# A change to a kernel

A Trainium2 kernel in Tile for eight cores. Each change is traced through the code before it is run; then its result is given, and at the end why.

## The inputs

From the reference program:

~~~python
kernel_name = 'mk_recurrent_d1_jaxref_r4_d0d26a'
~~~

The reference program's inputs, by name, type and shape, before any split over the cores:

~~~text
L0_attn_x: bfloat16 [16, 512, 256]
L0_attn_v_w: bfloat16 [256, 256]
L0_attn_v_b: bfloat16 [256]
L0_attn_out_w: bfloat16 [256, 256]
L0_attn_out_b: bfloat16 [256]
L0_attn_qmod_w: bfloat16 [256, 16]
L0_attn_qmod_b: bfloat16 [16]
L0_attn_kmod_w: bfloat16 [256, 16]
L0_attn_kmod_b: bfloat16 [16]
L0_attn_gate_w: bfloat16 [256, 256]
L0_attn_gate_b: bfloat16 [256]
L0_attn_mod_w: bfloat16 [256, 128]
L0_attn_mod_b: bfloat16 [128]
L0_attn_mod_basis: bfloat16 [8, 16, 16]
L0_attn_freqs: bfloat16 [16, 16, 8, 2]
L0_attn_amps: bfloat16 [16, 16, 8]
L0_attn_phases: bfloat16 [16, 16, 8]
L0_attn_cq_w: bfloat16 [256, 128]
L0_attn_ck_w: bfloat16 [256, 128]
L0_attn_ffn_w1: bfloat16 [256, 1024]
L0_attn_ffn_b1: bfloat16 [1024]
L0_attn_ffn_w2: bfloat16 [1024, 256]
L0_attn_ffn_b2: bfloat16 [256]
L0_attn_ln1_g: bfloat16 [256]
L0_attn_ln1_b: bfloat16 [256]
L0_attn_ln2_g: bfloat16 [256]
L0_attn_ln2_b: bfloat16 [256]
L0_ffn_w_gate: bfloat16 [704, 256]
L0_ffn_w_up: bfloat16 [704, 256]
L0_ffn_w_down: bfloat16 [256, 704]
~~~

## The kernel

This version passes the check below.

~~~python
import math
import numpy as np
import concourse.bass as bass
from concourse import mybir
from concourse.replica_groups import get_cc_xor_peer_info
F32 = mybir.dt.float32
F16 = mybir.dt.float16
BF = mybir.dt.bfloat16
A = mybir.AluOpType
AF = mybir.ActivationFunctionType
AX = mybir.AxisListType
PSUM = bass.MemoryType.PSUM
ALL = ("core_a", "core_b", "hbm")
GROUPS = [list(range(8))]
S, D, H, HD, M, CR = 512, 256, 16, 16, 16, 8
NI = 704
EPS = 1e-5
BIG = float(2**22)
MASKED = -60000.0
QK_SCALE = 0.15 / math.sqrt(8.0)
def input_shard_spec():
    return {
        "L0_attn_x": (ALL, None, None),
        "L0_attn_freqs": (ALL, None, None, None),
        "L0_attn_amps": (ALL, None, None),
        "L0_attn_phases": (ALL, None, None),
        "L0_ffn_w_gate": (ALL, None),
        "L0_ffn_w_up": (ALL, None),
        "L0_ffn_w_down": (ALL, None),
    }
def kernel(tc, ins, outs):
    nc = tc.nc
    V, G, ACT, PE = nc.vector, nc.gpsimd, nc.scalar, nc.tensor
    I = {k.replace("L0_attn_", "").replace("L0_", ""): v for k, v in ins.items()}
    out = outs[0]
    pos = np.arange(S, dtype=np.float64)
    p2 = np.sign(pos) * np.sqrt(pos + 1e-6) / math.sqrt(S)
    win = np.exp(-(pos**2) / (2.0 * (S / 4.0) ** 2))
    tab = np.stack([pos / S / (2 * math.pi), p2 / (2 * math.pi), 1.5 * win]).astype(np.float32)
    tab_d = nc.inline_tensor(tab.reshape(1, 3 * S), name="postab")
    gvec_d = nc.dram_tensor("gvec", [32, 640], F16)
    with (
        tc.tile_pool(name="cst", bufs=1) as cst,
        tc.tile_pool(name="wk", bufs=2) as wk,
        tc.tile_pool(name="ov", bufs=1) as ov,
        tc.tile_pool(name="ov2", bufs=1) as ov2,
        tc.tile_pool(name="ov3", bufs=1) as ov3,
        tc.tile_pool(name="ps", bufs=2, space=PSUM) as ps,
    ):
        def mm(shape, dt=F32, name="mm"):
            return ps.tile(shape, dt, name=name, tag="mm", bufs=1)
        def mb(shape, dt=F32, name="mb"):
            return ps.tile(shape, dt, name=name, tag="sc", bufs=6)
        rank = nc.sync.partition_id()
        xin = cst.tile([128, 8, D], BF, name="xin")
        xsrc = I["x"][:].flatten_outer_dims().rearrange("(t p) d -> p t d", p=128)
        tab_s = ov.tile([128, 2, S], F32, name="tab_s", offset=9216)
        tab_w = cst.tile([32, S], F32, name="tab_w")
        fr = cst.tile([128, 2, 2], BF, name="fr")
        amp = cst.tile([128, 2], BF, name="amp")
        ph = cst.tile([128, 2], BF, name="ph")
        wraw = ov2.tile([128, 768], BF, name="wraw", offset=0)
        V.memset(wraw[:], 0.0)
        nc.scalar.dma_start(out=fr[:], in_=I["freqs"][:].rearrange("h m w c -> (m w) h c"))
        nc.sync.dma_start(out=xin[:, 0:4, :], in_=xsrc[:, 0:4, :])
        nc.scalar.dma_start(out=ph[:], in_=I["phases"][:].rearrange("h m w -> (m w) h"))
        nc.sync.dma_start(out=xin[:, 4:8, :], in_=xsrc[:, 4:8, :])
        nc.gpsimd.dma_start(
            out=tab_s[:].rearrange("p a b -> p (a b)"), in_=tab_d[:, 0 : 2 * S].partition_broadcast(128)[:, 0, :]
        )
        nc.scalar.dma_start(out=wraw[0:88, 0:256], in_=I["ffn_w_gate"][:])
        nc.sync.dma_start(out=wraw[0:88, 256:512], in_=I["ffn_w_up"][:])
        for j in range(3):
            n = 256 if j < 2 else 192
            (nc.gpsimd if j == 2 else nc.scalar).dma_start(out=wraw[32 * j : 32 * j + 32, 512 : 512 + n], in_=I["ffn_w_down"][:][:, 256 * j : 256 * j + n])
        nc.gpsimd.dma_start(out=amp[:], in_=I["amps"][:].rearrange("h m w -> (m w) h"))
        def load_chunks(name, nch, n):
            t = cst.tile([128, nch, n], BF, name=name + "_s", tag="t_" + name)
            nc.sync.dma_start(out=t[:], in_=I[name][:].rearrange("(c p) n -> p c n", p=128))
            return t
        def load_row(name, n):
            t = cst.tile([1, n], BF, name=name + "_r")
            nc.sync.dma_start(out=t[:], in_=I[name][:].unsqueeze(0))
            return t
        mod_w = load_chunks("mod_w", 2, 128)
        mod_b = load_row("mod_b", 128)
        gate_w = load_chunks("gate_w", 2, 256)
        gate_b = load_row("gate_b", 256)
        basr = cst.tile([128, 256], BF, name="basr")
        nc.sync.dma_start(out=basr[:], in_=I["mod_basis"][:].rearrange("r h m -> r (h m)").partition_broadcast(16))
        cq_w = load_chunks("cq_w", 2, 128)
        ck_w = load_chunks("ck_w", 2, 128)
        qm_w = load_chunks("qmod_w", 2, 16)
        km_w = load_chunks("kmod_w", 2, 16)
        qm_b = load_row("qmod_b", 16)
        km_b = load_row("kmod_b", 16)
        nc.sync.dma_start(out=tab_w[:], in_=tab_d[:, 2 * S :].partition_broadcast(32)[:, 0, :])
        v_w = load_chunks("v_w", 2, 256)
        v_b = load_row("v_b", 256)
        out_wp = cst.tile([128, 4, 256], BF, name="out_wp")
        def late_loads():
            g2bc = cst.tile([128, 256], BF, name="g2bc")
            b2bc = cst.tile([128, 256], BF, name="b2bc")
            nc.sync.dma_start(out=g2bc[:], in_=I["ln2_g"][:].unsqueeze(0).partition_broadcast(128)[:, 0, :])
            nc.sync.dma_start(out=b2bc[:], in_=I["ln2_b"][:].unsqueeze(0).partition_broadcast(128)[:, 0, :])
            for hh in range(4):
                src = I["out_w"][:].rearrange("(g h d) n -> h d g n", h=4, d=16)[hh]
                for half in range(2):
                    nc.sync.dma_start(out=out_wp[32 * hh + 16 * half : 32 * hh + 16 * half + 16, :, :], in_=src)
            return [g2bc, b2bc, load_chunks("out_w", 2, 256), load_row("out_b", 256), load_row("ln1_g", 256), load_row("ln1_b", 256),
                    load_row("ffn_b1", 1024), load_row("ffn_b2", 256), load_chunks("ffn_w1", 2, 1024), load_chunks("ffn_w2", 8, 256)]
        ACT.preload_act_table(AF.Silu)
        ident = cst.tile([128, 128], F16, name="ident")
        flip = cst.tile([128, 128], F16, name="flip")
        m8 = cst.tile([128, 16], F16, name="m8")
        ampbd = cst.tile([128, 2, 2, 16], F16, name="ampbd")
        kmask = cst.tile([32, 8, 16], F16, name="kmask")
        baug = cst.tile([1, 2, 16, 32], F16, name="baug")
        vaug = cst.tile([128, 8, 16, 32], F16, name="vaug")
        hq = cst.tile([128, 4, 768], F16, name="hq")
        waug = cst.tile([128, 2, 2, 16, 32], F16, name="waug", tag="t_waug")
        ones = cst.tile([1, 128], F16, name="ones")
        inv512 = cst.tile([128, 1], F16, name="inv512")
        mhalf = cst.tile([128, 8], F32, name="mhalf")
        gv = cst.tile([32, 640], F16, name="gv")
        eps = cst.tile([128, 1], F32, name="eps")
        V.memset(eps[:], EPS)
        V.memset(mhalf[:], -0.5)
        V.memset(inv512[:], 1.0 / 512)
        V.memset(ones[:], 1.0)
        V.memset(gv[:, 0:128], MASKED)
        V.memset(gv[:, 638:640], MASKED)
        V.memset(baug[:], 0.0)
        V.memset(waug[:], 0.0)
        G.memset(ident[:], 0.0)
        G.memset(flip[:], 0.0)
        G.memset(m8[:], 1.0)
        G.memset(kmask[:], 1.0)
        G.affine_select(out=ident[:], in_=ident[:], compare_op=A.not_equal, fill=1.0, base=0, pattern=[[-1, 128]], channel_multiplier=1)
        G.affine_select(out=m8[:], in_=m8[:], compare_op=A.is_ge, fill=0.0, base=0, pattern=[[-8, 16]], channel_multiplier=1)
        G.affine_select(out=flip[:], in_=flip[:], compare_op=A.not_equal, fill=1.0, base=-127, pattern=[[1, 128]], channel_multiplier=1)
        G.affine_select(out=m8[:], in_=m8[:], compare_op=A.is_ge, fill=0.0, base=7, pattern=[[8, 16]], channel_multiplier=-1)
        G.memset(ampbd[:], 0.0)
        def rstd(var, n, name):
            rs = wk.tile([128, n], F32, name="rs" + name)
            G.tensor_scalar(out=rs[:], in0=var, scalar1=EPS, scalar2=None, op0=A.add)
            G.tensor_tensor(out=rs[:], in0=rs[:], in1=mhalf[:, 0:n], op=A.pow)
            return rs
        def rstd_act(var, n, name):
            rs = wk.tile([128, n], F32, name="rs" + name)
            ACT.activation(rs[:], var, AF.Sqrt, bias=eps[:])
            V.reciprocal(out=rs[:], in_=rs[:])
            return rs
        def stats(srcs, name, rstd=rstd):
            mv = wk.tile([128, len(srcs), 2], F32, name="mv" + name)
            for i, s in enumerate(srcs):
                st = wk.tile([128, 6], F32, name="st" + name, bufs=4)
                V.bn_stats(out=st[:], in_=s)
                V.bn_aggr(out=mv[:, i, :], in_=st[:])
            return mv, rstd(mv[:, :, 1], len(srcs), name)
        class Quant:
            def __init__(self, src, dst, y, m, nsc):
                self.src, self.dst, self.y, self.m, self.nsc, self.ri = src, dst, y, m, nsc[:, 0], nsc[:, 1]
                P, N = src.shape
                self.blk = lambda ap: ap.rearrange("p (a b) -> p a b", b=16)
                self.wide = lambda ap: ap.unsqueeze(2).to_broadcast([P, ap.shape[1], 16])
            def scale(self):
                self.scale1()
                self.scale2()
            def scale1(self):
                first = V.tensor_reduce(out=self.nsc, in_=self.blk(self.src), axis=AX.X, op=A.max, apply_absolute_value=True)
                V.tensor_scalar(out=self.nsc, in0=self.nsc, scalar1=-(1.0 + 3e-7) / 6.0, scalar2=-1e-12, op0=A.mult, op1=A.min)
                V.reciprocal(out=self.ri, in_=self.nsc)
                return first
            def scale2(self, eng=V):
                eng.tensor_tensor(out=self.blk(self.y), in0=self.blk(self.src), in1=self.wide(self.ri), op=A.mult)
                ACT.activation(self.m, self.y, AF.Abs, scale=BIG)
            def grid(self):
                for _ in range(2):
                    V.scalar_tensor_tensor(out=self.y, in0=self.m, scalar=1.5 * BIG, in1=self.y, op0=A.max, op1=A.subtract)
            def back(self, eng=G):
                eng.tensor_tensor(out=self.blk(self.dst), in0=self.blk(self.y), in1=self.wide(self.nsc), op=A.mult)
        def transpose_group(src_fn, dst, n_t, evac, alloc=mb):
            tp = alloc([128, 2, 128 * n_t], F16)
            for i in range(n_t):
                for c in range(2):
                    PE.transpose(tp[:, c, 128 * i : 128 * i + 128], src_fn(i, c), ident[:])
            evac(dst, tp[:])
        vcopy = lambda o, i: V.tensor_copy(out=o, in_=i)
        acopy = lambda o, i: ACT.copy(o, i)
        xn32 = ov2.tile([128, 8, D], F32, name="xn32", offset=16384)
        xn16 = cst.tile([128, 8, D], F16, name="xn16")
        xnT = cst.tile([128, 2, 1024], F16, name="xnT", tag="t_xnT")
        xqT = cst.tile([128, 2, 1024], F16, name="xqT", tag="t_xqT")
        xq = cst.tile([128, 8, D], F16, name="xq", tag="t_xq")
        mxs = [ov2.tile([128, 1024], F32, name=f"mx{b}", offset=24576 + 4096 * b) for b in range(2)]
        scx = cst.tile([128, 2, 2, 64], F32, name="scx")
        wq = ov2.tile([128, 768], F16, name="wq", offset=1536)
        yw = ov.tile([128, 768], F32, name="yw", offset=0)
        mw = ov.tile([128, 768], F32, name="mw", offset=3072)
        scw = cst.tile([128, 2, 48], F32, name="scw")
        wmine = cst.tile([128, 544], F16, name="wmine")
        kmine = cst.tile([32, S], F16, name="kmine")
        kmall = ov2.tile([32, 8, S], F16, name="kmall", offset=8192)
        wall = cst.tile([128, 8, 544], F16, name="wall")
        phs = cst.tile([128, 2], F32, name="phs")
        f32c = cst.tile([128, 2, 2], F32, name="f32c")
        amp32 = cst.tile([128, 2], F32, name="amp32")
        sins = ov3.tile([128, 2, S], F16, name="sins", offset=0)
        poolT = cst.tile([128, 2, 2], F16, name="poolT")
        MAGIC = 1.5 * 2**23
        x8 = lambda ap, b: ap[:, 4 * b : 4 * b + 4, :].rearrange("p t d -> p (t d)")
        qx = [Quant(x8(xn32[:], b), x8(xq[:], b), x8(xn32[:], b), mxs[b][:], scx[:, b]) for b in range(2)]
        qw = Quant(wraw[:], wq[:], yw[:], mw[:], scw[:])
        def ln0_stats(b):
            mv, rs = stats([xin[:, 4 * b + i, :] for i in range(4)], "0")
            nb = wk.tile([128, 4], F32, name="nb0")
            G.tensor_tensor(out=nb[:], in0=mv[:, :, 0], in1=rs[:], op=A.mult)
            G.tensor_scalar(out=nb[:], in0=nb[:], scalar1=-1.0, scalar2=None, op0=A.mult)
            return rs, nb
        def ln0(b, rs, nb):
            for i in range(4):
                t = 4 * b + i
                ACT.activation(xn32[:, t, :], xin[:, t, :], AF.Identity, scale=rs[:, i : i + 1], bias=nb[:, i : i + 1])
            G.tensor_copy(out=xn16[:, 4 * b : 4 * b + 4, :], in_=xn32[:, 4 * b : 4 * b + 4, :])
        def xn_transposes(b):
            transpose_group(lambda i, c: xn16[:, 4 * b + i, 128 * c : 128 * c + 128], xnT[:, :, 512 * b : 512 * b + 512], 4, acopy)
            for c in range(2):
                for i in range(4):
                    PE.matmul(pps[:, c, b : b + 1], xn16[:, 4 * b + i, 128 * c : 128 * c + 128], inv512[:], start=i == 0, stop=i == 3)
        def xq_transposes(b):
            transpose_group(lambda i, c: xq[:, 4 * b + i, 128 * c : 128 * c + 128], xqT[:, :, 512 * b : 512 * b + 512], 4, acopy)
        def sin(hh):
            ua = ov.tile([128, S], F32, name=f"ua{hh}", offset=13312 + 4096 * hh)
            ub = ov.tile([128, S], F32, name=f"ub{hh}", offset=15360 + 4096 * hh)
            V.tensor_scalar(out=ua[:], in0=tab_s[:, 1, :], scalar1=f32c[:, hh, 1:2], scalar2=phs[:, hh : hh + 1], op0=A.mult, op1=A.add)
            V.scalar_tensor_tensor(out=ua[:], in0=tab_s[:, 0, :], scalar=f32c[:, hh, 0:1], in1=ua[:], op0=A.mult, op1=A.add)
            V.tensor_scalar(out=ub[:], in0=ua[:], scalar1=MAGIC, scalar2=-MAGIC, op0=A.add, op1=A.add)
            V.tensor_tensor(out=ua[:], in0=ua[:], in1=ub[:], op=A.subtract)
            ACT.activation(sins[:, hh, :], ua[:], AF.Sin, scale=6.283185)
        def weight_transposes():
            wtp = mb([128, 352], F16)
            for half in range(2):
                for c in range(2):
                    o = half * 176 + c * 88
                    PE.transpose(wtp[:, o : o + 88], wq[0:88, half * 256 + c * 128 : half * 256 + c * 128 + 128], ident[0:88, 0:88])
            acopy(wmine[:, 0:352], wtp[:])
            wtd = [mb([128, 64], F16), mb([128, 64], F16), mm([128, 64], F16)]
            for j in range(3):
                for k in range(2):
                    PE.transpose(
                        wtd[j][:, 32 * k : 32 * k + 32],
                        wq[32 * j : 32 * j + 32, 512 + 128 * k : 640 + 128 * k],
                        ident[32 * j : 32 * j + 32, 32 * j : 32 * j + 32],
                        tile_position=(32 * j, 0),
                    )
                acopy(wmine[:, 352 + 64 * j : 416 + 64 * j], wtd[j][:])
        one1 = ones[0:1, 0:1]
        bcol = cst.tile([128, 8], F32, name="bcol")
        qk = cst.tile([128, 2, 2, 4, S], F16, name="qk")
        def projection_weights(z):
            for c in range(2):
                w = (cq_w, ck_w)[z][:, c, :].rearrange("p (h r) -> p h r", r=8)
                if z:
                    G.tensor_copy(out=waug[:, 1, c, :, 0:8], in_=w)
                else:
                    G.tensor_scalar(out=waug[:, 0, c, :, 0:8], in0=w, scalar1=QK_SCALE, scalar2=None, op0=A.mult)
                G.tensor_copy(out=waug[:, z, c, :, 8 + z], in_=(qm_w, km_w)[z][:, c, :])
            G.tensor_copy(out=baug[:, z, :, 8 + z], in_=(qm_b, km_b)[z][:])
            G.memset(baug[:, z, :, 9 - z], 1.0)
        def bias_columns(bcp, z):
            for g in range(4):
                PE.matmul(bcp[:, 4 * z + g : 4 * z + g + 1], baug[:, z, 4 * g : 4 * g + 4, :].rearrange("p a b -> p (a b)"), one1, start=True, stop=True)
        def project(b, z, gs):
            for g in gs:
                pj = mb([128, S])
                for c in range(2):
                    PE.matmul(pj[:], waug[:, z, c, 4 * g : 4 * g + 4, :].rearrange("p a b -> p (a b)"), xnT[:, c, 512 * b : 512 * b + 512], start=c == 0, stop=c == 1)
                ACT.activation(qk[:, z, b, g, :], pj[:], AF.Identity, bias=bcol[:, 4 * z + g : 4 * z + g + 1])
        def values(b):
            for t in (4 * b, 4 * b + 2):
                vp = mb([128, 2, D])
                for k in range(2):
                    for c in range(2):
                        PE.matmul(vp[:, k, :], xnT[:, c, 128 * (t + k) : 128 * (t + k) + 128], v_w[:, c, :], start=c == 0, stop=c == 1)
                acopy(vaug[:, t : t + 2, :, 0:16], vp[:].rearrange("p i (h d) -> p i h d", d=16))
        hbuf = ov.tile([128, 8, NI], F32, name="hbuf", offset=0)
        gated = [None]
        LATER = mybir.DependencyInfo(mybir.DependencyClass.NoSync, mybir.DependencyReason.DATA)
        def after_gates(inst):
            tc.add_manual_dep(inst.ins, gated[0].ins.name, LATER, reason="issue order")
        def gate_up(t):
            for half in range(2):
                gu = [mb([128, 352]) for _ in range(2)]
                for z in range(2):
                    for c in range(2):
                        PE.matmul(
                            gu[z][:],
                            xqT[:, c, 128 * t : 128 * t + 128],
                            wall[:, 4 * half : 4 * half + 4, 176 * z + 88 * c : 176 * z + 88 * c + 88],
                            start=c == 0,
                            stop=c == 1,
                        )
                sg = wk.tile([128, 352], F32, name="sg")
                ACT.activation(sg[:], gu[0][:], AF.Silu)
                gated[0] = V.tensor_tensor(out=hbuf[:, t, 352 * half : 352 * half + 352], in0=sg[:], in1=gu[1][:], op=A.mult)
        G.memset(hq[:, :, NI:], 0.0)
        def down_quant(t):
            mh = wk.tile([128, NI], F32, name="mh")
            sch = wk.tile([128, 2, 44], F32, name="sch")
            return Quant(hbuf[:, t, :], hq[:, t % 4, 0:NI], hbuf[:, t, :], mh[:], sch[:])
        quants = {t: down_quant(t) for t in range(3)}
        basbd = cst.tile([128, 16, 16], F16, name="basbd")
        modT = cst.tile([128, 2], F16, name="modT")
        gmx = cst.tile([2, 16], F32, name="gmx")
        gex = cst.tile([2, 16, 16], F32, name="gex")
        gde = cst.tile([2, 16, 16], F32, name="gde")
        wts = cst.tile([2, 16, 16], F16, name="wts")
        klhs = cst.tile([32, 8, 2, 16], F16, name="klhs")
        kth = ov3.tile([32, S], F32, name="kth", offset=2048)
        gt = {}
        def gating1():
            V.tensor_copy(out=poolT[:], in_=pps[:])
            gt["m"] = mps = mm([128, 2])
            for c in range(2):
                PE.matmul(mps[:], mod_w[:, c, :], poolT[:, c, :], start=c == 0, stop=False)
            PE.matmul(mps[:], mod_b[:], ones[0:1, 0:2], start=False, stop=True)
        def gating2():
            V.tensor_copy(out=modT[:], in_=gt["m"][:])
            gt["g"] = gps = mm([2, 256])
            for c in range(2):
                PE.matmul(gps[:], poolT[:, c, :], gate_w[:, c, :], start=c == 0, stop=False)
            PE.matmul(gps[:], ones[0:1, 0:2], gate_b[:], start=False, stop=False)
            PE.matmul(gps[:], modT[:], basbd[:].rearrange("p a b -> p (a b)"), start=False, stop=True)
        def gating3():
            gview = gt["g"][:].rearrange("p (h m) -> p h m", m=16)
            V.tensor_reduce(out=gmx[:], in_=gview, axis=AX.X, op=A.max)
            V.tensor_tensor(out=gex[:], in0=gview, in1=gmx[:].unsqueeze(2).to_broadcast([2, 16, 16]), op=A.subtract)
            ACT.activation(gex[:], gex[:], AF.Tanh, scale=0.5)
        def gating4():
            V.tensor_scalar(out=gde[:], in0=gex[:], scalar1=-1.0, scalar2=1.0, op0=A.mult, op1=A.add)
            V.reciprocal(out=gde[:], in_=gde[:])
            V.scalar_tensor_tensor(out=gex[:], in0=gex[:], scalar=1.0, in1=gde[:], op0=A.add, op1=A.mult)
            V.tensor_reduce(out=gmx[:], in_=gex[:], axis=AX.X, op=A.add)
            V.reciprocal(out=gmx[:], in_=gmx[:])
            V.tensor_tensor(out=wts[:], in0=gex[:], in1=gmx[:].unsqueeze(2).to_broadcast([2, 16, 16]), op=A.mult)
        def gating5():
            wtp2 = mm([32, 8, 2], F16)
            wflat = wts[:].rearrange("p a b -> p (a b)")
            for r in range(8):
                PE.transpose(wtp2[:, r, :], wflat[:, 32 * r : 32 * r + 32], ident[0:2, 0:2])
            V.tensor_tensor(
                out=klhs[:],
                in0=wtp2[:].unsqueeze(3).to_broadcast([32, 8, 2, 16]),
                in1=kmask[:].unsqueeze(2).to_broadcast([32, 8, 2, 16]),
                op=A.mult,
            )
        def kernel_values():
            kn = mm([32, S])
            for r in range(8):
                PE.matmul(kn[:], klhs[:, r, :, :].rearrange("p a b -> p (a b)"), kmall[:, r, :], start=r == 0, stop=r == 7)
            ACT.activation(kth[:], kn[:], AF.Tanh, scale=3.0)
            V.scalar_tensor_tensor(out=gv[:, 127:639], in0=kth[:], scalar=1.0, in1=tab_w[:], op0=A.add, op1=A.mult)
            nc.sync.dma_start(out=gvec_d[:], in_=gv[:])
        g2bc, b2bc, out_w, out_b, g1_r, be1_r, b1_r, b2_r, w1, w2 = late_loads()
        g2h = cst.tile([128, D], F32, name="g2h")
        b2h = cst.tile([128, D], F32, name="b2h")
        g1c = cst.tile([128, 2], F32, name="g1c")
        be1c = cst.tile([128, 2], F16, name="be1c")
        w1s = cst.tile([128, 2, 1024], F16, name="w1s")
        diag = cst.tile([128, 2, 128], F16, name="diag")
        b1c = cst.tile([128, 8], F32, name="b1c")
        vbc = cst.tile([128, 2], F16, name="vbc")
        ob_r = cst.tile([1, D], F16, name="ob_r")
        zb_r = cst.tile([1, D], F16, name="zb_r")
        def dense_parameters():
            G.tensor_scalar(out=g2h[:], in0=g2bc[:], scalar1=0.5, scalar2=None, op0=A.mult)
            G.tensor_scalar(out=b2h[:], in0=b2bc[:], scalar1=0.5, scalar2=None, op0=A.mult)
            cols = mm([128, 4])
            for c in range(2):
                PE.matmul(cols[:, c : c + 1], g1_r[:, 128 * c : 128 * c + 128], one1, start=True, stop=True)
                PE.matmul(cols[:, 2 + c : 3 + c], be1_r[:, 128 * c : 128 * c + 128], one1, start=True, stop=True)
            V.tensor_copy(out=g1c[:], in_=cols[:, 0:2])
            V.tensor_copy(out=be1c[:], in_=cols[:, 2:4])
            for c in range(2):
                V.tensor_scalar(out=w1s[:, c, :], in0=w1[:, c, :], scalar1=g1c[:, c : c + 1], scalar2=None, op0=A.mult)
                V.tensor_scalar(out=diag[:, c, :], in0=ident[:], scalar1=g1c[:, c : c + 1], scalar2=None, op0=A.mult)
            b1p = mm([128, 8])
            for f in range(8):
                for c in range(2):
                    PE.matmul(b1p[:, f : f + 1], w1[:, c, 128 * f : 128 * f + 128], be1c[:, c : c + 1], start=c == 0, stop=False)
                PE.matmul(b1p[:, f : f + 1], b1_r[:, 128 * f : 128 * f + 128], one1, start=False, stop=True)
            V.tensor_copy(out=b1c[:], in_=b1p[:])
            vbp = mm([128, 2])
            for c in range(2):
                PE.matmul(vbp[:, c : c + 1], v_b[:, 128 * c : 128 * c + 128], one1, start=True, stop=True)
            V.tensor_copy(out=vbc[:], in_=vbp[:])
            obp = mm([1, D])
            for c in range(2):
                PE.matmul(obp[:], vbc[:, c : c + 1], out_w[:, c, :], start=c == 0, stop=False)
            PE.matmul(obp[:], one1, out_b[:], start=False, stop=True)
            V.tensor_copy(out=ob_r[:], in_=obp[:])
            G.tensor_tensor(out=zb_r[:], in0=be1_r[:], in1=b2_r[:], op=A.add)
        pps = ps.tile([128, 2, 2], F32, name="pps", tag="cx", bufs=1)
        ET = mybir.EngineType
        with tc.manual_schedule(engines={ET.Pool, ET.DVE, ET.Activation, ET.PE}):
            l0 = ln0_stats(0)
            V.tensor_scalar(out=phs[:], in0=ph[:], scalar1=1.0 / (2 * math.pi), scalar2=None, op0=A.mult)
            V.tensor_copy(out=f32c[:], in_=fr[:])
            l1 = ln0_stats(1)
            ln0(0, *l0)
            qw.scale()
            projection_weights(1)
            xn_transposes(0)
            ln0(1, *l1)
            qx[0].scale1()
            qw.grid()
            qw.back()
            qx[0].scale2()
            bcp = mm([128, 8])
            bias_columns(bcp, 1)
            V.tensor_copy(out=bcol[:, 4:8], in_=bcp[:, 4:8])
            project(0, 1, (0, 1))
            weight_transposes()
            with tc.collective(replica_groups=GROUPS, shared_outs=[kmall[:], wall[:]], sems=2) as cc:
                cc.remote_dma_broadcast_einops(wall[:], wmine[:], remote_sem=cc.sems[1], repeat="R p f -> S p R f")
                G.tensor_tensor(out=basbd[:], in0=basr[:].rearrange("p (h m) -> p h m", m=16), in1=m8[:].unsqueeze(2).to_broadcast([128, 16, 16]), op=A.mult)
                projection_weights(0)
                xn_transposes(1)
                sin(0)
                project(0, 1, (2, 3))
                qx[1].scale1()
                gating1()
                qx[0].grid()
                qx[0].back()
                bcq = mm([128, 8])
                bias_columns(bcq, 0)
                gating2()
                V.tensor_copy(out=bcol[:, 0:4], in_=bcq[:, 0:4])
                project(0, 0, (0, 1))
                qx[1].scale2()
                V.tensor_copy(out=amp32[:], in_=amp[:])
                for hh in range(2):
                    V.tensor_scalar(out=ampbd[:, hh, hh, :], in0=m8[:], scalar1=amp32[:, hh : hh + 1], scalar2=None, op0=A.mult)
                gating3()
                project(0, 0, (2, 3))
                sin(1)
                gating4()
                xq_transposes(0)
                project(1, 1, (0, 1))
                kps = mm([32, S])
                for hh in range(2):
                    PE.matmul(kps[:], ampbd[:, hh, :, :].rearrange("p a b -> p (a b)"), sins[:, hh, :], start=hh == 0, stop=hh == 1)
                acopy(kmine[:], kps[:])
                cc.remote_dma_broadcast_einops(kmall[:], kmine[:], remote_sem=cc.sems[0], repeat="R p f -> S p R f")
                cc.wait_inc(cc.sems[0], 16, acquire=[kmall[:]])
                cc.wait_inc(cc.sems[1], 16, acquire=[wall[:]])
            G.affine_select(out=kmask[:], in_=kmask[:], compare_op=A.is_ge, fill=0.0, base=0, pattern=[[32, 8], [-16, 16]], channel_multiplier=1)
            G.affine_select(out=kmask[:], in_=kmask[:], compare_op=A.is_ge, fill=0.0, base=15, pattern=[[-32, 8], [16, 16]], channel_multiplier=-1)
            gate_up(0)
            qx[1].grid()
            qx[1].back()
            gate_up(1)
            gating5()
            gate_up(2)
            kernel_values()
            gate_up(3)
            xq_transposes(1)
            project(1, 1, (2, 3))
            quants[0].scale()
            gate_up(4)
            values(0)
            quants[0].grid()
            quants[0].back()
            gate_up(5)
            project(1, 0, (0, 1))
            quants[1].scale()
            gate_up(6)
            quants[1].grid()
            quants[1].back()
            gate_up(7)
            project(1, 0, (2, 3))
            quants[2].scale()
            values(1)
            quants[2].grid()
            quants[2].back()
            G.memset(vaug[:, :, :, 16:32], 1.0)
            dense_parameters()
        toep = [ov2.tile([128, 16, S], F16, name=f"toep{b}", offset=16384 * b) for b in range(2)]
        for q in range(8):
            base = gvec_d[:]
            src = bass.AP(tensor=base.tensor, offset=base.offset + 4 * q * 640, ap=[[1, 128], [640, 4], [1, S]])
            nc.sync.dma_start(out=toep[q // 4][:, 4 * (q % 4) : 4 * (q % 4) + 4, :], in_=src)
        ub = cst.tile([128, 8, D], F16, name="ub16")
        wb = cst.tile([128, 8, D], F16, name="wb16")
        hqTs = {}
        def down_transposes(t):
            tp = ps.tile([128, 6, 128], F16, name="dt", tag="cx", bufs=1)
            for k in range(6):
                PE.transpose(tp[:, k, :], hq[:, t % 4, 128 * k : 128 * k + 128], ident[:])
            hqTs[t] = wk.tile([128, 6, 128], F16, name="hqT")
            V.tensor_copy(out=hqTs[t][:], in_=tp[:])
        def down_matmul(t):
            dp = mm([128, D])
            for k in range(6):
                PE.matmul(dp[:], hqTs[t][:, k, :], wall[:, :, 352 + 32 * k : 384 + 32 * k], start=k == 0, stop=k == 5)
            th = wk.tile([128, D], F32, name="th")
            ACT.activation(th[:], dp[:], AF.Tanh, scale=0.5)
            s2 = wk.tile([128, D], F32, name="s2")
            V.scalar_tensor_tensor(out=s2[:], in0=th[:], scalar=1.0, in1=dp[:], op0=A.add, op1=A.mult)
            G.tensor_tensor(out=ub[:, t, :], in0=s2[:], in1=g2h[:], op=A.mult)
            G.tensor_tensor(out=s2[:], in0=s2[:], in1=b2h[:], op=A.mult)
            G.tensor_tensor(out=wb[:, t, :], in0=s2[:], in1=xin[:, t, :], op=A.add)
        ctxT = [cst.tile([128, 4, S], F16, name=f"ctxT{b}", tag=("t_xq", "t_xnT")[b]) for b in range(2)]
        turned = cst.tile([128, 16, 32], F32, name="turned", tag="t_ffn_w1")
        scaled = cst.tile([128, 16, 32], F16, name="scaled")
        recs = cst.tile([128, 8, 16], F32, name="recs")
        G.memset(scaled[:], 0.0)
        def attend(b, beside):
            for gp in range(2):
                where = {}
                def score_banks(parts):
                    scs = [ps.tile([128, 512], F32, name="sct", tag="sc", bufs=6) for _ in range(4)]
                    pts = [wk.tile([128, 512], BF, name="pt", bufs=16) for _ in range(4)]
                    last = {}
                    for n, (g, J, o) in enumerate(parts):
                        for hh in range(4):
                            r = 32 * hh
                            last[hh] = PE.matmul(
                                scs[hh][:, o : o + S - 128 * J],
                                qk[r : r + 32, 1, b, g, 128 * J : 128 * J + 128],
                                qk[r : r + 32, 0, b, g, 128 * J : S],
                                start=n == 0,
                                stop=False,
                                tile_position=(r, 0),
                            )
                            where[g, hh, J] = (pts[hh], o)
                    for hh in range(4):
                        for n, (g, J, o) in enumerate(parts):
                            mmi = PE.matmul(scs[hh][:, o : o + S - 128 * J], flip[:], toep[b][:, 4 * g + hh, 0 : S - 128 * J], start=False, stop=n == len(parts) - 1)
                            tc.add_manual_dep(mmi.ins, last[hh].ins.name, mybir.DependencyInfo(mybir.DependencyClass.Sync, mybir.DependencyReason.DATA), reason="row tile order")
                        ACT.activation(pts[hh][:], scs[hh][:], AF.Exp)
                    for item in (late.pop(0) if late else []) + (beside.pop(0) if beside else []):
                        item()
                def contexts(g, where=where):
                    cx = ps.tile([128, S], F32, name="cx", tag="cx", bufs=1)
                    for J in range(4):
                        for hh in range(4):
                            pt, o = where[g, hh, J]
                            PE.matmul(
                                cx[32 * hh : 32 * hh + 32, 128 * J : S],
                                vaug[:, 4 * b + J, 4 * g + hh, :],
                                pt[:, o : o + S - 128 * J],
                                start=J == 0,
                                stop=J == 3,
                                tile_position=(0, 32 * hh),
                            )
                    V.transpose(out=turned[:].rearrange("p a b -> p (a b)"), in_=cx[:])
                    r = recs[:, 4 * b + g, :]
                    V.reciprocal(out=r, in_=turned[:, :, 16])
                    V.tensor_tensor(out=scaled[:, :, 0:16], in0=turned[:, :, 0:16], in1=r.unsqueeze(2).to_broadcast([128, 16, 16]), op=A.mult)
                    V.transpose(out=ctxT[b][:, g, :], in_=scaled[:].rearrange("p a b -> p (a b)"))
                score_banks([(2 * gp, 2, 0), (2 * gp + 1, 2, 256)])
                for g in (2 * gp, 2 * gp + 1):
                    score_banks([(g, 0, 0)])
                    score_banks([(g, 1, 0), (g, 3, 384)])
                    late.append([lambda g=g, f=contexts: f(g)])
        late = []
        nT = ov3.tile([128, 2, 1024], F16, name="nT", offset=0)
        gT = ov.tile([128, 8, 1024], F16, name="gT", offset=0)
        n16 = cst.tile([128, 8, D], F16, name="n16", tag="t_xqT")
        res = cst.tile([128, 2, 4, D], BF, name="res", tag="t_waug")
        pieces = [(0, 0, 2), (0, 2, 2), (1, 0, 2), (1, 2, 1), (1, 3, 1)]
        every = [ov2.tile([128, 8, n, D], BF, name=f"every{4 * b + i}", offset=4096 * (4 * b + i)) for b, i, n in pieces]
        cmin = cst.tile([128, 1], F16, name="cmin")
        unsafe = cst.tile([1, 1], mybir.dt.int32, name="unsafe")
        def check_denominators():
            kept = wk.tile([128, 128], F32, name="tmp")
            flat = recs[:].rearrange("p a b -> p (a b)")
            V.tensor_scalar(out=kept[:], in0=flat, scalar1=1e-30, scalar2=1e30, op0=A.max, op1=A.min)
            V.tensor_tensor(out=kept[:], in0=kept[:], in1=flat, op=A.is_equal)
            V.tensor_reduce(out=cmin[:], in_=kept[:], axis=AX.X, op=A.min)
            count = mm([1, 1])
            PE.matmul(count[:], cmin[:], inv512[:], start=True, stop=True)
            V.tensor_scalar(out=unsafe[:], in0=count[:], scalar1=127.5 / 512, scalar2=None, op0=A.is_lt)
        def attend_with_max(b):
            with tc.For_i(0, 4) as g:
                for i in range(4):
                    n = 128 * (i + 1)
                    rows = wk.tile([128, 4, 32], F16, name="s2")
                    V.memset(rows[:, :, 16:32], 0.0)
                    for hh in range(4):
                        h, r = bass.ds(4 * g + hh, 1), 32 * hh
                        qks = wk.tile([32, 2, S], F16, name="mh")
                        V.tensor_copy(out=qks[:], in_=qk[r : r + 32, :, b, bass.ds(g, 1), :].rearrange("p z o s -> p z (o s)"))
                        sc = mb([128, n])
                        PE.matmul(sc[:], qks[:, 0, 128 * i : n], qks[:, 1, 0:n], start=True, stop=False)
                        for J in range(i + 1):
                            PE.matmul(sc[:, 128 * J : 128 * J + 128], toep[b][:, h, 128 * (i - J) : 128 * (i - J) + 128], flip[:], start=False, stop=J == i)
                        mx = wk.tile([128, 1], F32, name="rowmax")
                        V.tensor_reduce(out=mx[:], in_=sc[:], axis=AX.X, op=A.max, negate=True)
                        pr = wk.tile([128, 512], F16, name="sg")
                        ACT.activation(pr[:, 0:n], sc[:], AF.Exp, bias=mx[:])
                        tp = mb([128, n], F16)
                        for J in range(i + 1):
                            PE.transpose(tp[:, 128 * J : 128 * J + 128], pr[:, 128 * J : 128 * J + 128], ident[:])
                        pT = wk.tile([128, 512], F16, name="th")
                        V.tensor_copy(out=pT[:, 0:n], in_=tp[:])
                        cx = ps.tile([128, 32], F32, name="cxm", tag="cx", bufs=1)
                        for J in range(i + 1):
                            PE.matmul(cx[:], pT[:, 128 * J : 128 * J + 128], vaug[:, 4 * b + J, h, :], start=J == 0, stop=J == i)
                        V.reciprocal(out=mx[:], in_=cx[:, 16:17])
                        V.tensor_scalar(out=rows[:, hh, 0:16], in0=cx[:, 0:16], scalar1=mx[:], scalar2=None, op0=A.mult)
                    tr = mb([128, 128], F16)
                    PE.transpose(tr[:], rows[:].rearrange("p h d -> p (h d)"), ident[:])
                    V.tensor_copy(out=ctxT[b][:, bass.ds(g, 1), 128 * i : n], in_=tr[:].unsqueeze(1))
        def project_out(b, i, alloc):
            ap = alloc([128, 2, D])
            for k in range(2):
                t = 4 * b + i + k
                for g in range(4):
                    PE.matmul(ap[:, k], ctxT[b][:, g, 128 * (i + k) : 128 * (i + k) + 128], out_wp[:, g, :], start=g == 0, stop=False)
                PE.matmul(ap[:, k], ones[0:1, 0:128], ob_r[:], start=False, stop=False)
                PE.matmul(ap[:, k], ident[:], xn16[:, t, :], start=False, stop=True)
            return ap, *stats([ap[:, k] for k in range(2)], "1")
        def normalise(b, i, ap, mv, rs):
            for k in range(2):
                V.tensor_scalar(out=n16[:, 4 * b + i + k, :], in0=ap[:, k], scalar1=mv[:, k, 0:1], scalar2=rs[:, k : k + 1], op0=A.subtract, op1=A.mult)
        def transpose_n(b, i, n, alloc, evac):
            t = 4 * b + i
            transpose_group(lambda k, c: n16[:, t + k, 128 * c : 128 * c + 128], nT[:, :, 128 * t : 128 * (t + n)], n, evac, alloc)
        def post1(b, alloc):
            return [
                lambda: normalise(b, 0, *project_out(b, 0, alloc)),
                lambda: normalise(b, 2, *project_out(b, 2, alloc)),
                lambda: transpose_n(b, 0, 4, alloc, vcopy),
            ]
        def ffn1(b, fs):
            for f in fs:
                fp = mb([128, S])
                for c in range(2):
                    PE.matmul(fp[:], w1s[:, c, 128 * f : 128 * f + 128], nT[:, c, 512 * b : 512 * b + 512], start=c == 0, stop=c == 1)
                ACT.activation(gT[:, f, 512 * b : 512 * b + 512], fp[:], AF.Gelu, bias=b1c[:, f : f + 1])
        def ffn2_products(b, i, zp, ks):
            for k in ks:
                t = 4 * b + i + k
                for f in range(8):
                    PE.matmul(zp[:, k], gT[:, f, 128 * t : 128 * t + 128], w2[:, f, :], start=f == 0, stop=False)
                PE.matmul(zp[:, k], ones[0:1, 0:128], zb_r[:], start=False, stop=False)
                for c in range(2):
                    PE.matmul(zp[:, k, 128 * c : 128 * c + 128], nT[:, c, 128 * t : 128 * t + 128], diag[:, c, :], start=False, stop=c == 1)
        def ffn2_result(b, i, zp, n, rstd=rstd):
            mv, rs = stats([zp[:, k] for k in range(n)], "2", rstd)
            for k in range(n):
                t = 4 * b + i + k
                tmp = wk.tile([128, D], F32, name="tmp")
                V.scalar_tensor_tensor(out=tmp[:], in0=zp[:, k], scalar=mv[:, k, 0:1], in1=ub[:, t, :], op0=A.subtract, op1=A.mult)
                V.scalar_tensor_tensor(out=res[:, b, i + k, :], in0=tmp[:], scalar=rs[:, k : k + 1], in1=wb[:, t, :], op0=A.mult, op1=A.add)
        def ffn2(b, i, n):
            zp = mb([128, n, D])
            ffn2_products(b, i, zp, range(n))
            ffn2_result(b, i, zp, n, rstd_act)
        def gather(cc):
            for arm in tc.SwitchCoreId([ET.Pool]):
                mine = arm.logical % 8
                to_first = [get_cc_xor_peer_info(arm.logical - mine + r, r, node_id_4=arm.node_id_4) for r in range(8)]
                first = to_first[mine]
                for m, (b, i, n) in enumerate(pieces if mine else []):
                    cc.remote_dma(
                        every[m][:, mine].rearrange("p i d -> p (i d)"),
                        res[:, b, i : i + n].rearrange("p i d -> p (i d)"),
                        remote_sem=cc.sems[m],
                        pid=first.peer_pid,
                        routing_id=first.peer_routing_id,
                        dma_engine_mask=first.peer_dma_mask,
                    )
                if mine == 0:
                    cc.wait_entry_barrier(synchronizes=[e[:] for e in every])
                    for m in range(len(pieces)):
                        cc.wait_inc(cc.sems[m], sum(bin(c.peer_dma_mask).count("1") for c in to_first[1:]), acquire=[every[m][:]])
            with tc.If(rank == 0):
                for m, (b, i, n) in enumerate(pieces):
                    dst = out[:].rearrange("(r b) (i p) d -> b p r i d", b=2, p=128)[b]
                    nc.sync.dma_start(out=dst[:, 0, i : i + n], in_=res[:, b, i : i + n])
                    for r in range(1, 8, 2 // n):
                        if n == 2 or r == 7:
                            nc.sync.dma_start(out=dst[:, r, i : i + n], in_=every[m][:, r])
                        else:
                            nc.sync.dma_start(out=dst[:, r : r + 2, i], in_=every[m][:, r : r + 2, 0])
        dt = [(lambda t=t: down_transposes(t)) for t in range(8)]
        dm = [(lambda t=t: down_matmul(t)) for t in range(8)]
        def quantise(t):
            q = down_quant(t)
            q.scale1()
            q.scale2(V if t < 4 else G)
            q.grid()
            q.back()
        dq = [(lambda t=t: quantise(t)) for t in range(8)]
        p1 = post1(0, mm)
        quantise(3)
        with tc.manual_schedule(engines={ET.PE}):
            attend(0, [[], [], [dt[0]], [dm[0], dq[4]], [dt[1]], [dm[1], dq[5]], [dt[2]], [dm[2], dq[6]], [dt[3]], [dm[3], dq[7]]])
            attend(1, [[], [p1[0]], [p1[1]], [dt[4], p1[2]], [dm[4]], [dt[5]], [dm[5]], [dt[6]], [dm[6], dt[7]], [dm[7]]])
            late.pop(0)[0]()
            ffn1(0, range(5))
            check_denominators()
            ffn1(0, (5, 6, 7))
        flag = nc.values_load(unsafe[0:1, 0:1], min_val=0, max_val=1)
        with tc.If(flag != 0):
            for b in range(2):
                attend_with_max(b)
            for item in post1(0, mb):
                item()
            ffn1(0, range(8))
        with tc.manual_schedule(engines={ET.PE, ET.Pool, ET.DVE, ET.Activation}):
            with tc.collective(replica_groups=GROUPS, shared_outs=[e[:] for e in every], sems=len(pieces)) as cc:
                a0 = project_out(1, 0, mb)
                a2 = project_out(1, 2, mb)
                z0 = mb([128, 2, D])
                ffn2_products(0, 0, z0, (0,))
                normalise(1, 0, *a0)
                normalise(1, 2, *a2)
                ffn2_products(0, 0, z0, (1,))
                z2 = mb([128, 2, D])
                ffn2_products(0, 2, z2, (0,))
                transpose_n(1, 0, 2, mb, acopy)
                ffn2_products(0, 2, z2, (1,))
                transpose_n(1, 2, 2, mb, acopy)
                ffn2_result(0, 0, z0, 2)
                ffn2_result(0, 2, z2, 2)
                ffn1(1, range(8))
                ACT.preload_act_table(AF.Sqrt)
                for i in range(4):
                    ffn2(1, i, 1)
                gather(cc)
~~~

## The check

Each version is built for the chip and then run in the instruction-level simulator with its race detector on. The run must end, and the outputs must be finite and agree with the reference within bounds. A version can fail by a data race, a semaphore race, a deadlock, NaN or inf, wrong values, a read of memory that it has not written, or a refusal by the build. The simulator fills memory that was never written with NaN and refuses most reads of bytes that still belong to an earlier tile. Tile gives a tile its slot at its first write; tiles of one tag take their slots in the order in which the code first writes them, while other ready work may be reordered; a deadlock over slots is found when the kernel is built.

## Change 1, to the kernel above

~~~diff
--- before.py
+++ after.py
@@ -172,9 +172,10 @@
                 V.tensor_scalar(out=self.nsc, in0=self.nsc, scalar1=-(1.0 + 3e-7) / 6.0, scalar2=-1e-12, op0=A.mult, op1=A.min)
                 V.reciprocal(out=self.ri, in_=self.nsc)
                 return first
-            def scale2(self, eng=V):
+            def scale2(self, eng=V, absolute=True):
                 eng.tensor_tensor(out=self.blk(self.y), in0=self.blk(self.src), in1=self.wide(self.ri), op=A.mult)
-                ACT.activation(self.m, self.y, AF.Abs, scale=BIG)
+                if absolute:
+                    ACT.activation(self.m, self.y, AF.Abs, scale=BIG)
             def grid(self):
                 for _ in range(2):
                     V.scalar_tensor_tensor(out=self.y, in0=self.m, scalar=1.5 * BIG, in1=self.y, op0=A.max, op1=A.subtract)
@@ -506,6 +507,7 @@
                 PE.matmul(dp[:], hqTs[t][:, k, :], wall[:, :, 352 + 32 * k : 384 + 32 * k], start=k == 0, stop=k == 5)
             th = wk.tile([128, D], F32, name="th")
             ACT.activation(th[:], dp[:], AF.Tanh, scale=0.5)
+            yield
             s2 = wk.tile([128, D], F32, name="s2")
             V.scalar_tensor_tensor(out=s2[:], in0=th[:], scalar=1.0, in1=dp[:], op0=A.add, op1=A.mult)
             G.tensor_tensor(out=ub[:, t, :], in0=s2[:], in1=g2h[:], op=A.mult)
@@ -516,6 +518,13 @@
         scaled = cst.tile([128, 16, 32], F16, name="scaled")
         recs = cst.tile([128, 8, 16], F32, name="recs")
         G.memset(scaled[:], 0.0)
+        running = []
+        def advance(items):
+            started = running + [item() for item in items]
+            running.clear()
+            for rest in started:
+                if rest is not None and next(rest, True) is None:
+                    running.append(rest)
         def attend(b, beside):
             for gp in range(2):
                 where = {}
@@ -540,8 +549,7 @@
                             mmi = PE.matmul(scs[hh][:, o : o + S - 128 * J], flip[:], toep[b][:, 4 * g + hh, 0 : S - 128 * J], start=False, stop=n == len(parts) - 1)
                             tc.add_manual_dep(mmi.ins, last[hh].ins.name, mybir.DependencyInfo(mybir.DependencyClass.Sync, mybir.DependencyReason.DATA), reason="row tile order")
                         ACT.activation(pts[hh][:], scs[hh][:], AF.Exp)
-                    for item in (late.pop(0) if late else []) + (beside.pop(0) if beside else []):
-                        item()
+                    advance((late.pop(0) if late else []) + (beside.pop(0) if beside else []))
                 def contexts(g, where=where):
                     cx = ps.tile([128, S], F32, name="cx", tag="cx", bufs=1)
                     for J in range(4):
@@ -630,9 +638,13 @@
             t = 4 * b + i
             transpose_group(lambda k, c: n16[:, t + k, 128 * c : 128 * c + 128], nT[:, :, 128 * t : 128 * (t + n)], n, evac, alloc)
         def post1(b, alloc):
+            def project(i):
+                got = project_out(b, i, alloc)
+                yield
+                normalise(b, i, *got)
             return [
-                lambda: normalise(b, 0, *project_out(b, 0, alloc)),
-                lambda: normalise(b, 2, *project_out(b, 2, alloc)),
+                lambda: project(0),
+                lambda: project(2),
                 lambda: transpose_n(b, 0, 4, alloc, vcopy),
             ]
         def ffn1(b, fs):
@@ -692,16 +704,17 @@
         def quantise(t):
             q = down_quant(t)
             q.scale1()
-            q.scale2(V if t < 4 else G)
+            q.scale2(G, False)
+            yield
+            V.tensor_scalar(out=q.m, in0=q.y, scalar1=BIG, scalar2=0.0, op0=A.mult, op1=A.abs_max)
             q.grid()
             q.back()
         dq = [(lambda t=t: quantise(t)) for t in range(8)]
         p1 = post1(0, mm)
-        quantise(3)
-        with tc.manual_schedule(engines={ET.PE}):
-            attend(0, [[], [], [dt[0]], [dm[0], dq[4]], [dt[1]], [dm[1], dq[5]], [dt[2]], [dm[2], dq[6]], [dt[3]], [dm[3], dq[7]]])
-            attend(1, [[], [p1[0]], [p1[1]], [dt[4], p1[2]], [dm[4]], [dt[5]], [dm[5]], [dt[6]], [dm[6], dt[7]], [dm[7]]])
-            late.pop(0)[0]()
+        with tc.manual_schedule(engines={ET.PE, ET.Pool, ET.DVE, ET.Activation}):
+            attend(0, [[dq[3]], [dt[0]], [dm[0]], [dq[4]], [dt[1]], [dm[1]], [dt[2], dq[5]], [dm[2]], [dq[6]], [dt[3]]])
+            attend(1, [[dm[3]], [dq[7], p1[0]], [dt[4]], [dm[4], p1[1]], [dt[5]], [p1[2]], [dm[5], dt[6]], [dm[6]], [], [dt[7], dm[7]]])
+            advance(late.pop(0))
             ffn1(0, range(5))
             check_denominators()
             ffn1(0, (5, 6, 7))
@@ -709,13 +722,13 @@
         with tc.If(flag != 0):
             for b in range(2):
                 attend_with_max(b)
-            for item in post1(0, mb):
-                item()
+            for item in post1(0, mb) + [lambda: None]:
+                advance([item])
             ffn1(0, range(8))
         with tc.manual_schedule(engines={ET.PE, ET.Pool, ET.DVE, ET.Activation}):
             with tc.collective(replica_groups=GROUPS, shared_outs=[e[:] for e in every], sems=len(pieces)) as cc:
-                a0 = project_out(1, 0, mb)
-                a2 = project_out(1, 2, mb)
+                a0 = project_out(1, 0, mm)
+                a2 = project_out(1, 2, lambda shape: ps.tile(shape, F32, name="a2", tag="cx", bufs=1))
                 z0 = mb([128, 2, D])
                 ffn2_products(0, 0, z0, (0,))
                 normalise(1, 0, *a0)
~~~

### Trace

1. The hunks in order.
 - `scale2` gains `absolute`, which can skip the ACT Abs into `m`.
 - `down_matmul` becomes a generator. Its yield falls after the Tanh, so the second read of `dp` (tag "mm", bufs=1) moves past it.
 - `running`/`advance` are new, and the `attend` loop now calls `advance`.
 - `post1`: the two projections become generators that yield between `project_out` and `normalise`.
 - `quantise` does its multiply on Pool, yields, then computes the absolute value on DVE into `q.m`.
 - The attention block is now manually scheduled on PE, Pool, DVE and ACT, with new lists.
 - The `If` branch drives `post1` through `advance`.
 - In the last block `a0` moves to tag "mm" and `a2` to tag "cx".

2. How `advance` orders things. `started = running + [item() for item in items]` evaluates every `item()` first. A plain function such as `down_transposes`, `contexts` or `transpose_n` therefore issues its instructions at that point, before any suspended generator resumes. A generator's call issues nothing. Then the loop resumes old generators first and starts new ones in list order. `next(rest, True)` gives None at a yield, which keeps the generator, and True at its end, which drops it. Each generator has one yield, so it takes two calls.

3. How many calls are there? Per `gp` there is 1 + 2·2 = 5 `score_banks`, so 10 per `attend`, and each list has 10 entries. Contexts are appended after calls 2, 4, 7 and 9 and popped at calls 3, 5, 8 and the next call 0. Call 0 of `attend(1)` pops the last context of b=0. The counts agree.

4. The quantiser. Is `m` written before `grid`? `V.tensor_scalar(out=q.m, in0=q.y, scalar1=BIG, scalar2=0.0, op0=A.mult, op1=A.abs_max)` gives max(|y·BIG|, 0), the same value as Abs with scale BIG, and it stands before `q.grid()`. Its operands are fp32 in SBUF. The Pool multiply reads `hbuf` and `sch`, both in SBUF, so the rule in the Trainium skill's GPSIMD page that Pool has no PSUM access is not touched. `quants[...]` still call `scale()` with the Abs. This place closes.

5. Does `hq[:, t % 4]` keep its order? In `attend(0)`, call 0 starts q3 and call 1 issues dt0 and then finishes q3. Call 3 starts q4, and call 4 finishes it, writing slot 0 after dt0's read. dt1 (call 4) precedes q5's finish (call 7). dt2 (call 6) precedes q6's finish (call 9). dt3 (call 9) precedes q7's finish in `attend(1)` call 2. dt4 at that same call reads slot 0, written by q4. Each overwrite comes after the read, and each read after its write.

6. The "mm" bank in `attend(0)`. There is one slot, so a tile must see its last reader before the next tile's first write can proceed.
 - dm0: starts in call 2, finishes in call 3.
 - dm1: call 5, then call 6.
 - dm2: call 7, then call 8.
 - dm3: starts in `attend(1)` call 0, finishes in call 1.
 No other mm tile lies inside any of these spans.

7. `attend(1)`, calls 1 and 2. In call 1 dm3 is in `running`, so its `scalar_tensor_tensor` on `dp` issues first. Then q7 starts, and `project(0)` starts and takes mm for `ap`. In call 2 dt4 issues (tag cx), q7 finishes, and `normalise(0, 0, ...)` reads `ap` for the last time. `running` is then empty and mm can be freed.

8. `attend(1)`, call 3: `[dm[4], p1[1]]`. The context is issued by its `item()`, then both generators start in list order.
 - dm4 runs `dp = mm([128, D])`, its six matmuls and `ACT.activation(th[:], dp[:], AF.Tanh, scale=0.5)`, then stops at the yield. The read `V.scalar_tensor_tensor(out=s2[:], in0=th[:], ..., in1=dp[:], ...)` has not been issued.
 - `project(2)` then runs `project_out(0, 2, mm)`. Its `ap = alloc([128, 2, D])` is a second tile of tag "mm" with `bufs=1`, and PE matmuls write it. After those comes `stats`, whose `V.bn_stats` reads `ap`.
 dm4's remaining read comes only in call 4, when `advance` resumes it.

9. Can that order resolve? The first matmul into `ap` needs the slot of `dp`, which is free only after all accessors of `dp`, the `scalar_tensor_tensor` of call 4 among them. That instruction is on DVE. In DVE's listed order the `bn_stats` on `ap` stands in front of it, and `bn_stats` waits for the matmuls into `ap`. So: matmul(ap) waits for the release of `dp`, the release waits for the `scalar_tensor_tensor`, that waits behind `bn_stats` on DVE, and `bn_stats` waits for matmul(ap). The cycle is closed.

10. Could the scheduler lift the `scalar_tensor_tensor` ahead of `bn_stats`? The old block fixed only `engines={ET.PE}`, leaving DVE free to move ready work. The new one reads `engines={ET.PE, ET.Pool, ET.DVE, ET.Activation}`, so DVE keeps the written order. Is there another mm slot? `mm` passes `bufs=1`, and 6 (sc) + 1 (mm) + 1 (cx) fill the eight banks. No escape is visible.

11. The remaining calls.
 - Call 5: `transpose_n` takes mm after call 4 finished dm4 and `normalise(0, 2)`.
 - Calls 6 and 7: dm5 starts, then finishes before dm6 starts.
 - Call 9: dt7 issues at its `item()`, ahead of dm7's start.
 - `advance(late.pop(0))` finishes dm7 before `ffn1` and `check_denominators`.
 These are in order.

12. The `If` branch. In its third `advance`, `transpose_n` runs at `item()`, before `normalise(0, 2)` resumes. It therefore transposes the `n16` rows of tiles 2 and 3 left by the main path. That would be a stale value, but only when the flag is set, and it costs nothing while the branch is not taken.

13. Last block. `a0` takes mm and `a2` takes cx, both last read by the `normalise` calls. No other mm or cx tile follows there, since `ffn2`, `transpose_n` and `z0`/`z2` use sc. This closes.

14. Weighing. The certain fault is call 3 of `attend(1)`: two live tiles on the single mm slot, with the older tile's last reader behind the newer tile's reader on an order-fixed DVE. It does not depend on data and should be met when slots are assigned at build time. The stale transpose in the `If` branch ranks well below it. The forecast is a deadlock over the mm slot.

Verdict before the run: it deadlocks (chance of passing: 4 in 100).

### Result

The version deadlocked.

~~~text
concourse.bass_interp.DeadlockException: Deadlock detected!
Tile every0_851 (needed by I-2719, InstRemoteDMABroadcastHostgenTriggerAnt from kernel.py::729) is waiting for a slot of tag 'offset=0 bytes=8192 bufs=1 align_bytes=32' of pool 'ov2' (bufs=1); live tiles on the bytes of that tag's free slots: toep0_829.
Tile every2_852 (needed by I-2719, InstRemoteDMABroadcastHostgenTriggerAnt from kernel.py::729) is waiting for a slot of tag 'offset=8192 bytes=8192 bufs=1 align_bytes=32' of pool 'ov2' (bufs=1); live tiles on the bytes of that tag's free slots: toep0_829.
Tile every4_853 (needed by I-2719, InstRemoteDMABroadcastHostgenTriggerAnt from kernel.py::729) is waiting for a slot of tag 'offset=16384 bytes=8192 bufs=1 align_bytes=32' of pool 'ov2' (bufs=1); live tiles on the bytes of that tag's free slots: toep1_830.
Tile every6_854 (needed by I-2719, InstRemoteDMABroadcastHostgenTriggerAnt from kernel.py::729) is waiting for a slot of tag 'offset=24576 bytes=4096 bufs=1 align_bytes=32' of pool 'ov2' (bufs=1); live tiles on the bytes of that tag's free slots: toep1_830.
Tile every7_855 (needed by I-2719, InstRemoteDMABroadcastHostgenTriggerAnt from kernel.py::729) is waiting for a slot of tag 'offset=28672 bytes=4096 bufs=1 align_bytes=32' of pool 'ov2' (bufs=1); live tiles on the bytes of that tag's free slots: toep1_830.
Tile mm_1494 (needed by I-1495, InstMatmult from kernel.py::630) is waiting for a slot of tag 'mm' (without tag= or offset=, a tile's tag is its name) of pool 'ps' (bufs=1); all of that tag's slots are held by mm_1485.
If the tiles on a line above must be live at the same time, raise bufs= for their tag or give some of them another tag.
If tiles on the same bytes must be live at the same time, give one of them other bytes, for example with offset= or a larger ring window.
Core 0, ins I-1496, InstMatmult from kernel.py::630 deadlocked waiting for instruction I-1495, InstMatmult from kernel.py::630 to start in instruction I-1496
[cut]
~~~

## Trying a fix

Steps 8 to 10 found this fault. The message's `mm_1485` fits the `dp` of `dm[4]`, and `mm_1494` the `ap` of `p1[1]`, whose matmuls I-1495 and I-1496 stand at line 630. The `every` lines follow from unreleased `toep` tiles. Step 12's stale transpose is mended too.

~~~diff
--- before.py
+++ after.py
@@ -714,5 +714,5 @@
         with tc.manual_schedule(engines={ET.PE, ET.Pool, ET.DVE, ET.Activation}):
             attend(0, [[dq[3]], [dt[0]], [dm[0]], [dq[4]], [dt[1]], [dm[1]], [dt[2], dq[5]], [dm[2]], [dq[6]], [dt[3]]])
-            attend(1, [[dm[3]], [dq[7], p1[0]], [dt[4]], [dm[4], p1[1]], [dt[5]], [p1[2]], [dm[5], dt[6]], [dm[6]], [], [dt[7], dm[7]]])
+            attend(1, [[dm[3]], [dq[7], p1[0]], [dt[4], p1[1]], [dm[4]], [dt[5]], [p1[2]], [dm[5], dt[6]], [dm[6]], [], [dt[7], dm[7]]])
             advance(late.pop(0))
             ffn1(0, range(5))
@@ -723,6 +723,7 @@
             for b in range(2):
                 attend_with_max(b)
-            for item in post1(0, mb) + [lambda: None]:
-                advance([item])
+            first, second, turn = post1(0, mb)
+            for items in ([first], [second], [], [turn]):
+                advance(items)
             ffn1(0, range(8))
         with tc.manual_schedule(engines={ET.PE, ET.Pool, ET.DVE, ET.Activation}):
~~~

In call 2 `advance` resumes `p1[0]` before it starts `p1[1]`; in call 3 it resumes `p1[1]` before `dm[4]` starts. Each `mm` tile then has its last reader issued before the next first write, and `p1[2]` in call 5 still follows both. The `cx`, `hqT`, `pt` and `hq` orders stay as counted. The extra empty `advance` in the `If` only finishes `normalise`. The main risk is a second fault hidden behind the build's deadlock. Chance of passing: 88 in 100.

The patched version stopped with an error in the simulator.

~~~text
concourse.bass_interp.WorkerFailure: Worker process crashed during simulation: 1 (exit code 1), 2 (exit code 1), 3 (exit code 1), 4 (exit code 1), 5 (exit code 1), 6 (exit code 1), 7 (exit code 1), 8 (exit code 1)
Worker 1 raised NotImplementedError: DVE TensorScalarPtr wait:S[Pool_88]>=42 out=[dt.float32@mh_888_set:[[704, 128], [1, 704]]] in=[dt.float32@hbuf_220_set+2112:[[5632, 128], [1, 704]], 4194304, 0] op0=AluOpType.mult reverse0=False op1=AluOpType.abs_max reverse1=False apply_transpose=False is_tensor_scalar_addr=False is_scalar_tensor_tensor=False is_tensor_tensor_scan=False negate_second_output=False  update:S[DVE_88]++1 layer=timed_kernel: abs_max has no VectorE implementation on trn2 (neuron-cc rejects it); use GpSimd
(The other workers' errors are in this exception's `raised`, and on stderr.)
~~~

### A second try, on top of the first

The first fault is gone: the build no longer reports the slot deadlock, and another fault that it hid now shows in the simulator. Worker 1 raises `abs_max has no VectorE implementation on trn2` for an instruction that writes `mh_888` from `hbuf_220_set+2112` with the scalar 4194304. Since 2112 is 3 · 704 and 4194304 is `BIG`, this is `quantise(3)`, at the added line `V.tensor_scalar(out=q.m, in0=q.y, scalar1=BIG, scalar2=0.0, op0=A.mult, op1=A.abs_max)`. Step 4 passed its arithmetic but not its engine. The message prints only this worker's error; the others likely hit the same line. A repair has to give `|y · BIG|` before `q.grid()`. Two Vector instructions, a multiply by `-BIG` and then the maximum with `y · BIG`, keep that work off ACT as the change intends. No other printed line uses `abs_max`.

~~~diff
--- before.py
+++ after.py
@@ -707,5 +707,6 @@
             q.scale2(G, False)
             yield
-            V.tensor_scalar(out=q.m, in0=q.y, scalar1=BIG, scalar2=0.0, op0=A.mult, op1=A.abs_max)
+            V.tensor_scalar(out=q.m, in0=q.y, scalar1=-BIG, scalar2=None, op0=A.mult)
+            V.scalar_tensor_tensor(out=q.m, in0=q.y, scalar=BIG, in1=q.m, op0=A.mult, op1=A.max)
             q.grid()
             q.back()
~~~

`BIG` is a power of two, so both products are exact and their maximum equals the former `Abs`. The kernel already uses `mult` and `max` on the Vector engine, and `grid` already writes over its own `in1` at equal addresses. Both instructions stand before `q.grid()` and take no new tile, so the slot orders remain. The run stopped early in the attention block, so a race or wrong value further on could still show. Chance of passing: 88 in 100.

The patched version passed the check.

The run confirms that the slot order resolves and that the two Vector instructions run with values within the bounds; the patched version was not run on a chip. The patch cures both faults. It gives up the single-instruction absolute value and starts `p1[1]` one call earlier. No run tested the `If` hunk alone, and nothing printed shows that the check took that branch, so the mended transpose is not proven.

## Why change 1 failed

The rule is that a tile of a one-slot tag gets the slot at its first write, once the earlier tile's last reader is done. Under `engines={ET.PE, ET.Pool, ET.DVE, ET.Activation}` that reader keeps its written place, here on DVE behind the `bn_stats` of the newer tile, which waits for the matmuls that need the slot. Before change 1, `down_matmul` had no yield, so `dp` was fully read before the next `mm` tile was written.

The deadlock hid a second rule: an operation must exist on the engine that issues it. By the simulator's message, `abs_max` has no Vector implementation on trn2. The kernel before the change took the absolute value with `AF.Abs` on ACT.

On a chip. The build stops while the instructions are being ordered, so no program exists and nothing reaches a chip.

The trace in hindsight. Steps 8 to 10 decided the deadlock, and they hold; step 10's question of another slot is settled by the message, which found all of the tag's slots held.

Step 4 does not hold where it closes the quantiser. Its arithmetic is right, but it checked only that Pool reads no PSUM, and never whether DVE has `abs_max`. Once the slots resolved, the simulator stopped there.

Step 12's second fault, `transpose_n` issued before `normalise(0, 2)` resumes in the `If` branch, holds for the failing version by the code. The patched version does not have it: an empty `advance` finishes `normalise(0, 2)` before the transpose's item is called. What that branch would have computed was not shown by any run.

To carry over. When a yield moves a tile's last read into a later call, list for each call which tiles of a `bufs=1` tag are still unread, and which other tile of that tag is first written before that read in the code. If the engine of the read has a fixed order, check that nothing in front of the read on that engine waits, directly or through other engines, for the newer tile. When work moves to another engine, check that this engine has the operation, as well as that the arithmetic agrees.
